# A change to a kernel

A Trainium2 kernel in raw Bass. Each change is traced through the code before it is run; then its result is given, and at the end why.

## The inputs

From the reference program:

~~~python
kernel_name = 'mk_xattn_ffn_d4_seqx_r8_10d64e'
~~~

The reference program's inputs, by name, type and shape:

~~~text
x: float32 [4, 256, 256]
ctx_1024: float32 [4, 256, 128]
fside_BxSx2_0: float32 [4, 256, 2]
L0_xattn_in_proj_w: float32 [256, 128]
L0_xattn_conv_w: float32 [256, 1, 4]
L0_xattn_conv_b: float32 [256]
L0_xattn_x_proj_w: float32 [40, 256]
L0_xattn_dt_proj_w: float32 [256, 8]
L0_xattn_dt_proj_b: float32 [256]
L0_xattn_A_log: float32 [256, 16]
L0_xattn_D: float32 [256]
L0_ffn_gate_w: float32 [8, 256]
L0_ffn_w1: float32 [8, 128, 256]
L0_ffn_w2: float32 [8, 256, 128]
L0_ffn_w3: float32 [8, 128, 256]
L0_ffn_sw1: float32 [128, 256]
L0_ffn_sw2: float32 [256, 128]
L0_ffn_sw3: float32 [128, 256]
L1_xattn_Wq: float32 [256, 256]
L1_xattn_Wkv: float32 [128, 512]
L1_xattn_Wout: float32 [256, 256]
L1_xattn_bout: float32 [256]
L1_ffn_w_fc: float32 [1024, 256]
L1_ffn_w_proj: float32 [256, 1024]
L2_xattn_Wq: float32 [128, 128]
L2_xattn_bq: float32 [128]
L2_xattn_Wk: float32 [128, 128]
L2_xattn_bk: float32 [128]
L2_ffn_norm1_w: float32 [256]
L2_ffn_norm2_w: float32 [256]
L2_ffn_wq: float32 [256, 2048]
L2_ffn_wk: float32 [256, 512]
L2_ffn_wv: float32 [256, 512]
L2_ffn_wo: float32 [2048, 256]
L2_ffn_gate_w: float32 [256, 8]
L2_ffn_w1: float32 [8, 256, 512]
L2_ffn_w3: float32 [8, 256, 512]
L2_ffn_w2: float32 [8, 512, 256]
L3_xattn_Wq: float32 [256, 2048]
L3_xattn_Wk: float32 [128, 2048]
L3_xattn_Wv: float32 [128, 2048]
L3_xattn_Wo: float32 [2048, 256]
L3_xattn_gq: float32 [128]
L3_xattn_gk: float32 [128]
L3_ffn_gate_w: float32 [64, 256]
L3_ffn_mask_up_w: float32 [8, 256, 8]
L3_ffn_gate_proj_w: float32 [8, 176, 256]
L3_ffn_up_proj_w: float32 [8, 176, 256]
L3_ffn_down_proj_w: float32 [8, 256, 176]
L3_ffn_inv_map: int32 [8, 8]
~~~

## The kernel

This version passes the check below. Parts that the changes do not touch are left out, as marked.

~~~python
from contextlib import ExitStack
import concourse.bass as bass
import numpy as np
from concourse import mybir
ALU = mybir.AluOpType
ACT = mybir.ActivationFunctionType
AX = mybir.AxisListType
F32 = mybir.dt.float32
BF16 = mybir.dt.bfloat16
I32 = mybir.dt.int32
U32 = mybir.dt.uint32
P = 128
B, S, D, C = 4, 256, 256, 128
TOK = B * S
NT = TOK // P
KD = D // P
HALF = 512
# ... lines 18 to 20 left out
class Steps:
    def __init__(self, eng, sem):
        self.eng, self.sem, self.base, self.n = eng, sem, 0, 0
    def __call__(self, ins):
        ins.then_inc(self.sem, 1)
        self.n += 1
        self.eng.wait_ge(self.sem, self.base + self.n)
    def enter(self, turn, per_turn):
        self.outer, self.per_turn = self.base + self.n, per_turn
        self.base, self.n = turn * per_turn + self.outer, 0
    def leave(self, turns):
        assert self.n == self.per_turn, (self.n, self.per_turn)
        self.base, self.n = self.outer + turns * self.per_turn, 0
# ... lines 34 to 54 left out
class Room:
    def __init__(self, tensor, size):
        self.tensor, self.size, self.at = tensor, size, 0
    def take(self, *shape, dt=F32, rows=P):
        n = int(np.prod(shape))
        words = n if dt in (F32, I32, U32) else (n + 1) // 2
        a = self.tensor[0:rows, self.at:self.at + words]
        self.at += words
        assert self.at <= self.size, (self.at, self.size)
        if dt != F32:
            a = a.bitcast(dt)
        names = " ".join(f"d{i}" for i in range(len(shape)))
# ... lines 67 to 80 stand in the diff
    step(pool.tensor_tensor(out, v, minus_half, ALU.pow))
    step(pool.tensor_tensor(h, v, minus_half, ALU.mult))
    for _ in range(1):
        step(pool.tensor_tensor(t1, out, out, ALU.mult))
        step(pool.tensor_tensor(t1, t1, h, ALU.mult))
        step(pool.tensor_tensor(t1, t1, three_halves, ALU.add))
# ... lines 87 to 95 left out
def setup(g):
    s = g.sem
    def sync(sp):
        x_t = g.d["x"].rearrange("(i p) d -> p i d", p=P)
        for h in range(2):
            sp.dma_start(g.X[:, 4 * h:4 * h + 4, :], x_t[:, 4 * h:4 * h + 4, :]).then_inc(s["x_in"], 16)
        sp.dma_start(g.CT, g.d["ctxT"]).then_inc(s["ctx_in"], 16)
    def tensor(pe):
        pe.wait_ge(s["ident"], 3)
    def gpsimd(pool):
        pool.memset(g.ident, 0.0).then_inc(s["ident"], 1)
        pool.wait_ge(s["ident"], 1)
        pool.affine_select(out=g.ident, in_=g.ident, compare_op=ALU.not_equal, fill=1.0, base=0,
                           pattern=[[-1, P]], channel_multiplier=1).then_inc(s["ident"], 1)
        pool.wait_ge(s["ident"], 2)
        pool.tensor_copy(g.identb, g.ident).then_inc(s["ident"], 1)
# ... lines 112 to 115 left out
    return dict(sync=sync, gpsimd=gpsimd, tensor=tensor)
def after_layer(g):
    count = g.done_count
    def wait(eng):
        if count:
            eng.wait_ge(g.sem["layer_done"], count)
    return {name: wait for name in ENGINES}
def recycle(g):
    s = g.sem
    def gpsimd(pool):
# ... lines 126 to 136 stand in the diff
            dve.wait_ge(s["x_in"], 32)
        for i in range(NT):
            ins = dve.bn_stats(out=g.stats[:, i, :], in_=src[:, i, :])
        step(ins)
# ... lines 141 to 179 stand in the diff
    NS, E2, DR, TAPS = 16, 2, 8, 4
    ra = g.roomA
    ra.at = 0
    g.roomB.at = 0
    rb = g.roomB
# ... lines 185 to 200 left out
    A = ra.take(E2 * NS)
# ... lines 202 to 209 left out
    def sync(sp):
        for a, name in ((w_in, "m_in"), (small, "m_small"), (w_xp, "m_xp"), (w_dt, "m_dt")):
            sp.dma_start(a, d[name]).then_inc(s["m_weights"], 16)
# ... lines 213 to 292 left out
        act.activation(y_flat, x_flat, ACT.Tanh, scale=0.5).then_inc(s["m_thz"], 1)
# ... lines 294 to 298 left out
        act.activation(e, e, ACT.Exp, scale=-1.0).then_inc(s["m_e"], 1)
# ... lines 300 to 313 left out
    def vector(dve):
        step = g.dve_steps
# ... lines 316 to 390 left out
        for b in range(4):
            dve.wait_ge(s["m_back"], b + 1)
            xs = g.X[:, 2 * b:2 * b + 2, :].rearrange("p i d -> p (i d)")
            dve.tensor_tensor(xs, xs, g.bank(b), ALU.add).then_inc(s["layer_done"], 1)
    def gpsimd(pool):
        pool.memset(zeros, 0.0).then_inc(s["m_zeros"], 1)
        pool.wait_ge(s["m_zeros"], 1)
        for r in range(3):
            pool.tensor_copy(sel[32 * r:32 * r + 32], g.ident[32 * r:32 * r + 32, 32 * r:32 * r + 32]
                             .unsqueeze(2).to_broadcast([2 * NS, 2 * NS, P])).then_inc(s["m_sel"], 1)
            pool.wait_ge(s["m_sel"], r + 1)
        with pool.Fori(0, NS) as n:
            pool.wait_ge(s["m_scanned"], n * 2 + 4)
            pool.wait_ge(s["m_c_copied"], n + 1)
# ... lines 405 to 411 stand in the diff
    E = 8
    soft = scores == "softmax"
    def tensor_logits(pe):
        pe.wait_ge(s["xt_ready"], r.xt_done)
# ... lines 416 to 432 left out
    def scalar(act):
        logits = g.ps[:, 3 * HALF:3 * HALF + NT * E]
        if not soft:
            act.wait_ge(s[pre + "logits"], 1)
            act.activation(r.a, logits, ACT.Exp, scale=-1.0).then_inc(s[pre + "exp"], 1)
        else:
            act.wait_ge(s[pre + "shift"], 1)
            act.activation(r.b, r.b, ACT.Exp).then_inc(s[pre + "exp"], 1)
        for k in range(2 * E):
            act.wait_ge(s[pre + "cb_psum"], k + 1)
            act.copy(r.cb[:, k // 2, (k % 2) * HALF:(k % 2 + 1) * HALF], g.bank(k % 2)).then_inc(s[pre + "cb"], 1)
    def vector(dve):
        step = g.dve_steps
        logits = g.ps[:, 3 * HALF:3 * HALF + NT * E]
        t3 = lambda a: a.rearrange("p (t e) -> p t e", e=E)
        pair = [P, NT, E, E]
# ... lines 449 to 486 left out
    room = g.roomA
    room.at = 0
# ... lines 489 to 491 left out
    wroom.at = g.weights_at
# ... lines 493 to 495 left out
    g.weights_at = wroom.at
    def sync(sp):
        sp.dma_start(w_gate, d["f0_gate"]).then_inc(s["f0_weights"], 16)
        for kt in range(KD):
            sp.dma_start(w_up[:, kt], d["f0_up"][:, kt]).then_inc(s["f0_weights"], 16)
        sp.dma_start(w_down, d["f0_down"]).then_inc(s["f0_weights"], 16)
# ... lines 502 to 526 left out
    def scalar(act):
        for half in range(2):
            for e in range(E):
                q = (half * E + e) % 2
                act.wait_ge(s["f0_gc"], half * E + e + 1)
                act.activation(th[:, q], gc[:, q], ACT.Tanh, scale=0.5).then_inc(s["f0_th"], 1)
    def vector(dve):
        step = g.dve_steps
# ... lines 535 to 554 left out
            dve.tensor_tensor(x4, x4, sums, ALU.add).then_inc(s["layer_done"], 1)
# ... lines 556 to 561 left out
    base = g.done_count
    g.done_count += 2
    head = norm(g)
    r.xt_done = g.xt_done
    ranked = router(g, s, "f0_", w_gate, r, "sigmoid", early=lambda pe: up(pe, 0, 0))
    return [dict(sync=sync, vector=credits)] + head + [dict(tensor=weights_in)] + ranked + [
        dict(tensor=tensor, scalar=scalar, vector=vector)]
def attn1(g):
    s, d = g.sem, g.d
    H, HD, SLOT, PARTS, ROWS = 32, 8, 64, 6, 51
    HP = H // 2
    Q_SLOTS, K_SLOTS = (4, 2, 5), (5, 1, 4)
    room = g.roomA
    room.at = 0
    aug = [room.take(NT, H, SLOT, dt=BF16) for _ in range(2)]
    spent = Room(g.roomB.tensor, 8000)
    tr = [room.take(HP, S, dt=BF16), spent.take(HP, S, dt=BF16)]
    trD = [room.take(HP, S, dt=BF16), spent.take(HP, S, dt=BF16)]
    V = room.take(NT, H, HD + 1)
# ... lines 581 to 584 left out
    w.at = g.weights_at
    w_q, w_kv, w_out = w.take(KD, D), w.take(2 * D), w.take(KD, D)
    bias = w.take(D)
    pos = w.take(NT, 2)
    g.weights_at = w.at
# ... lines 590 to 592 left out
    t1, t2 = w.take(H, HD), w.take(H, HD)
# ... lines 594 to 602 left out
    def sync(sp):
        for a, name in ((w_q, "a1_q"), (w_kv, "a1_kv"), (w_out, "a1_out"), (pos, "a1_pos")):
            sp.dma_start(a, d[name]).then_inc(s["a1_weights"], 16)
        sp.dma_start(bias, d["a1_bias"].partition_broadcast(P)).then_inc(s["a1_weights"], 16)
        sp.dma_start(raw8[:, 0:KD * 4 * D], d["f1_fc"].rearrange("p k n -> p (k n)")).then_inc(s["f1_weights"], 16)
        sp.dma_start(raw8[:, KD * 4 * D:], d["f1_proj"].rearrange("p f n -> p (f n)")).then_inc(s["f1_weights"], 16)
    def tensor(pe):
# ... lines 610 to 662 left out
            def weigh(hp):
                if hp == 0:
                    pe.wait_ge(s["a1_o_read"], t + 1)
                    pe.wait_ge(s["a1_vb"], t + 1)
                pe.wait_ge(s["a1_exp"], t * HP + hp + 1)
                for m in range(2):
                    h = 2 * hp + m
                    for kt in range(2):
                        ins = pe.matmul(g.ps[32 * (h % 4):32 * (h % 4) + HD + 1, 4 * HALF + (h // 4) * S:4 * HALF + (h // 4 + 1) * S],
                                        Vb[:, kt, h, :], PT[:, hp % 2, m, kt, :], start=(kt == 0), stop=(kt == 1))
                ins.then_inc(s["a1_pv"], 1)
# ... lines 674 to 712 left out
        for bank in range(4):
            kt, t0 = bank // 2, 4 * (bank % 2)
# ... lines 715 to 724 left out
    def scalar(act):
# ... lines 726 to 728 left out
        for u in range(2 * NT + 1):
# ... lines 730 to 737 left out
            if u:
# ... lines 739 to 742 left out
                act.copy(a[:, :, second:second + HD], res[:, (u - 1) % 2]).then_inc(s["a1_p2"], 1)
                first = (Q_SLOTS, K_SLOTS)[which][0] * HD
                src = a[:, :, first:first + HD].unsqueeze(2).to_broadcast([P, H, 2, HD])
                if which:
                    dst = a[:, :, 0:4 * HD].rearrange("p h (a b c) -> p h a b c", a=2, b=2)[:, :, :, 0, :]
                else:
                    dst = a[:, :, 0:2 * HD].rearrange("p h (a c) -> p h a c", a=2)
                act.copy(dst, src).then_inc(s["a1_dup1"], 1)
        act.sem_inc(s["a1_tr"], 2)
        act.wait_ge(s["a1_proj_read"], 2 * NT)
        def turn(t, D, A):
            def copies(k):
                which, r = (1, 0, 0)[k // 4], k % 4
                act.wait_ge(s["a1_tr_psum"], (t + 1) * 12 + k + 1)
                dst = (trD if k >= 8 else tr)[which][:, 8 * (r % 2):8 * (r % 2) + 8, (r // 2) * P:(r // 2 + 1) * P]
                act.copy(dst, g.bank(k % 2).bitcast(BF16).rearrange("p (h t) -> p h t", t=P)).then_inc(s["a1_tr"], 1)
            if D:
                act.wait_ge(s["a1_pv"], t * HP + 2)
                act.copy(Vb, V[:, tile_of(t, 0, 2), :, :]).then_inc(s["a1_vb"], 1)
            if D and A:
                act.wait_ge(s["a1_kd"], t + 1)
            for hp in range(HP):
# ... lines 765 to 767 left out
                if D:
                    act.wait_ge(s["a1_tsc"], t * HP + hp + 1)
                    act.wait_ge(s["a1_pv"], t * HP + hp + 1)
                    act.activation(PT[:, hp % 2].rearrange("p m k q -> p (m k q)"), g.ps[:, 2 * HALF:4 * HALF], ACT.Exp,
                                   scale=float(HD) ** -0.5).then_inc(s["a1_exp"], 1)
            if D:
                act.wait_ge(s["a1_pv"], t * HP + HP + 2)
                act.copy(ot.rearrange("p g q -> p (g q)"), g.ps[:, 4 * HALF:8 * HALF]).then_inc(s["a1_ot"], 1)
# ... lines 776 to 779 left out
        with act.Fori(0, B - 1) as b:
            turn(b, True, True)
        turn(B - 1, True, False)
        for bank in range(4):
            act.wait_ge(s["a1_at_psum"], bank + 1)
# ... lines 785 to 792 stand in the diff
            pool.wait_ge(s["a1_aug"], u + 1)
            pool.tensor_copy(a[:, :, 3 * HD:4 * HD], a[:, :, c:c + HD]).then_inc(s["a1_dup2"], 1)
        pool.wait_ge(s["f1_wmax"], 1)
        pool.partition_all_reduce(f1.allmax[:, 1:3], f1.amax[:, 1:3], P, bass.bass_isa.ReduceOp.max).then_inc(s["f1_allmax"], 1)
    def vector(dve):
        step = g.dve_steps
# ... lines 799 to 818 left out
        dve.wait_ge(s["a1_ones"], 3)
# ... lines 820 to 853 left out
        def turn(t, D, A):
            if D:
                part = bass.ds(t * TOK, TOK) if not isinstance(t, int) else slice(t * TOK, (t + 1) * TOK)
                inv = f1.inv_w[:, bass.ds(t, 1)] if not isinstance(t, int) else f1.inv_w[:, t:t + 1]
                step(quantise(dve, step, w8[:, part], raw8[:, part], inv, tmp[:, 0:TOK], tmp[:, TOK:]))
            if A:
                for hp in range(HP):
                    dve.wait_ge(s["a1_nat"], (t + 1) * HP + hp + 1)
                    scores = g.ps[:, 0:2 * HALF].rearrange("p (m q k) -> p m q k", m=2, k=S)
                    dve.tensor_reduce(maxneg[:, :, 2 * hp:2 * hp + 2].rearrange("p q m -> p m q"), scores, AX.X, ALU.max,
                                      negate=True).then_inc(s["a1_max_read"], 1)
# ... lines 865 to 901 left out
        for k in range(4):
            xs = g.X[:, 2 * k:2 * k + 2, :]
            dve.wait_ge(s["a1_out"], k + 1)
            step(dve.tensor_tensor(xs, xs, g.bank(4 + k).rearrange("p (i d) -> p i d", d=D), ALU.add))
            dve.tensor_tensor(xs, xs, bias.unsqueeze(1).to_broadcast([P, 2, D]), ALU.add).then_inc(s["layer_done"], 1)
    head = norm(g)
    xt_done = g.xt_done
# ... lines 909 to 922 stand in the diff
    h8 = room.take(F, TOK, dt=BF16)
# ... lines 924 to 930 stand in the diff
        pool.wait_ge(s["f1_hm"], 1)
        pool.partition_all_reduce(allmax[:, 3:4], hm, P, bass.bass_isa.ReduceOp.max).then_inc(s["f1_allmax"], 1)
    def tensor(pe):
        for half in range(2):
            pe.wait_ge(s["f1_x8"], half + 1)
            for kt in range(KD):
                for t in range(4):
                    ins = pe.transpose(g.bank(2 * half + kt).bitcast(BF16)[:, t * P:(t + 1) * P],
# ... lines 939 to 944 stand in the diff
                pe.wait_ge(s["f1_relu"], f + 1)
                for half in range(2):
                    for kt in range(KD):
# ... lines 948 to 953 stand in the diff
                pe.wait_ge(s["f1_zeroed"], 1)
                for bank in range(4):
                    pe.matmul(g.bank(bank), g.identb, zeros, start=True, stop=True)
            for i in range(NT):
                ins = pe.matmul(g.ps[:, i * D:(i + 1) * D], h8[:, f, i * P:(i + 1) * P], w8_pr[:, f, :],
# ... lines 959 to 964 stand in the diff
                act.wait_ge(s["f1_x8t_psum"], 2 * half + kt + 1)
                act.copy(x8T[:, kt, half * HALF:(half + 1) * HALF], g.bank(2 * half + kt).bitcast(BF16)[:, 0:HALF])\
                   .then_inc(s["f1_x8t"], 1)
        act.wait_ge(s["f1_prod"], 1)
        act.sem_inc(s["f1_relu"], 2)
        with act.Fori(0, F // 2) as it:
            for q in range(2):
                f = it * 2 + q
                act.wait_ge(s["f1_h_psum"], f + 1)
                act.activation(hT[:, bass.ds(f, 1), :].rearrange("p f t -> p (f t)"),
                               g.ps[:, (4 + 2 * q) * HALF:(6 + 2 * q) * HALF], ACT.Relu, scale=prod[:, 0:1]).then_inc(s["f1_relu"], 1)
        act.wait_ge(s["f1_prod"], 2)
        for f in range(F):
            if f >= 4:
                act.wait_ge(s["f1_h8"], f - 3)
# ... lines 980 to 985 stand in the diff
        dve.wait_ge(s["f1_allmax"], 2)
        step(dve.tensor_scalar(scale[:, 0:1], allmax[:, 0:1], 1 / FP8_MAX, 1e-6, ALU.mult, ALU.max))
        step(dve.reciprocal(inv[:, 0:1], scale[:, 0:1]))
# ... lines 989 to 994 left out
        dve.tensor_tensor(prod[:, 0:1], scale[:, 0:1], scale[:, 1:2], ALU.mult).then_inc(s["f1_prod"], 1)
        for f in range(F):
            dve.wait_ge(s["f1_relu"], f + 3)
            ins = dve.tensor_reduce(hmax[:, f:f + 1], hT[:, f, :], AX.X, ALU.max)
        step(ins)
        dve.tensor_reduce(hm, hmax, AX.X, ALU.max).then_inc(s["f1_hm"], 1)
        dve.wait_ge(s["f1_allmax"], 3)
        step(dve.tensor_tensor(allmax[:, 3:4], allmax[:, 3:4], allmax[:, 3:4], ALU.mult))
        step(dve.tensor_scalar(scale[:, 3:4], allmax[:, 3:4], 1 / FP8_MAX, 1e-6, ALU.mult, ALU.max))
# ... lines 1004 to 1117 stand in the diff
    KV, HQ, HD = 4, 4, P
    SCALE = float(HD) ** -0.5
    NU = HQ * B
    room = g.roomA
    room.at = 0
    g.XR = room.take(NT, D)
    qT, kT, V = room.take(HQ, TOK), room.take(TOK), room.take(NT, P)
    OT = room.take(HQ, TOK)
# ... lines 1126 to 1128 left out
    gain, mask = g.late.take(2), room.take(P, dt=BF16)
    top, total, inv = room.take(3, 2), room.take(3, 2), room.take(3, 2)
    slots = g.late.take(2, ATTN3_WORDS)
    g.attn3_end = room.at
    def parts(q):
        w, at = slots[:, q], 0
# ... lines 1135 to 1139 left out
    def sync(sp):
        for a, name in ((gain, "a3_gain"), (cos, "a3_cos"), (sin, "a3_sin")):
            sp.dma_start(a, d[name]).then_inc(s["a3_small"], 16)
        with sp.Fori(0, KV // 2) as it:
            for q in range(2):
                sp.wait_ge(s["a3_turn"], it * 2 + q + 1)
                sp.dma_start(slots[:, q], d["a3_w"][bass.ds(it * 2 + q, 1), :, :].rearrange("a p n -> (a p) n"))\
                  .then_inc(s[f"a3_w{q}"], 16)
    def gpsimd(pool):
# ... lines 1149 to 1152 left out
        with pool.Fori(0, KV) as kv:
            for r in range(5):
                dst = kT if r == 0 else qT[:, r - 1, :]
                pool.wait_ge(s["a3_turned"], kv * 5 + r + 1)
                pool.tensor_tensor(dst, ra[:, r % 2], rb[:, r % 2], ALU.add).then_inc(s["a3_rope"], 1)
    def tensor(pe):
        pe.wait_ge(s["a3_mask"], 2)
        pe.wait_ge(s["xt_ready"], xt_done)
# ... lines 1161 to 1203 left out
                def weigh(u):
                    b = u % B
                    bank = g.bank(4 + u % 2)
                    if u == 0:
                        pe.wait_ge(s["a3_proj_read"], kv * 6 + 5)
                    pe.wait_ge(s["a3_pt"], kv * NU + u + 1)
                    if u >= 2:
                        pe.wait_ge(s["a3_ot"], kv * NU + u - 1)
                    pe.matmul(bank[:, 0:S], V[:, 2 * b, :], PT[:, u % 2, 0:S], start=True, stop=False)
                    pe.matmul(bank[:, P:S], V[:, 2 * b + 1, :], PT[:, u % 2, S:3 * P], start=False, stop=True)\
                      .then_inc(s["a3_pv"], 1)
# ... lines 1215 to 1232 left out
    def scalar(act):
        with act.Fori(0, KV) as kv:
# ... lines 1235 to 1245 left out
            def exps(u):
# ... lines 1247 to 1249 left out
                for qt, (a, b) in enumerate(((0, P), (P, 3 * P))):
                    ins = act.activation(Pn[:, u % 3, a:b], g.bank(u % 3)[:, a:b], ACT.Exp, scale=SCALE,
                                         bias=top[:, u % 3, qt:qt + 1], accum_out=total[:, u % 3, qt:qt + 1])
# ... lines 1253 to 1263 left out
    def vector(dve):
        step = g.dve_steps
# ... lines 1266 to 1268 left out
        with dve.Fori(0, KV) as kv:
# ... lines 1270 to 1281 left out
            def maxima(u):
# ... lines 1283 to 1286 left out
                dve.tensor_scalar(top[:, u % 3, :], top[:, u % 3, :], SCALE, None, ALU.mult).then_inc(s["a3_top"], 1)
# ... lines 1288 to 1293 left out
            def keep(u):
                h, b = u // B, u % B
                dve.wait_ge(s["a3_pv"], kv * NU + u + 1)
                dve.tensor_copy(OT[:, h, b * S:(b + 1) * S], g.bank(4 + u % 2, S)).then_inc(s["a3_ot"], 1)
# ... lines 1298 to 1308 left out
            for k in range(4):
                dve.wait_ge(s["a3_out"], kv * 4 + k + 1)
                xs = g.XN[:, 2 * k:2 * k + 2, :].rearrange("p i d -> p (i d)")
                ins = dve.tensor_tensor(xs, xs, g.bank(6 + k % 2), ALU.add)
                ins.then_inc(s["a3_added"], 1)
            dve.wait_ge(s["a3_added"], kv * 4 + 5)
            dve.sem_inc(s["a3_turn"], 1)
            step.leave(KV)
    def credits(dve):
        dve.sem_inc(s["a3_turn"], 2)
        dve.sem_inc(s["a3_added"], 1)
        dve.sem_inc(s["a3_rope"], 1)
    head = norm(g, transposed=False) + norm(g, src=g.XN, dst=g.XR, rms=True, gain=gain)
    xt_done = g.xt_done
    loads = dict(sync=sync, gpsimd=gpsimd, scalar=lambda act: act.wait_ge(s["a3_small"], 48),
                 vector=credits)
    return [loads] + head + [dict(tensor=tensor, scalar=scalar, vector=vector)]
MOE3_WORDS = KD * 8 * P + 4 * D
MOE3_BLOCKS = (2 * TOK + 8 * (P - 1)) // P
def moe3(g):
    s, d = g.sem, g.d
    E, F, NB = 8, 4, MOE3_BLOCKS
    WB = 4
    GROUPS = (0, 1, 3, 8, 15, NB)
    room = g.roomA
    room.at = NT * D
    gain, w_gate = g.late.take(2), g.late.take(KD, E)
# ... lines 1336 to 1346 left out
    over, blocks, base, ends = room.take(E, E), room.take(E), room.take(E), room.take(E)
# ... lines 1348 to 1353 left out
    again.at = rows_at
# ... lines 1355 to 1357 left out
    kept.at = max(g.attn3_end, room.at)
    first, ones = kept.take(P, dt=BF16), kept.take(P, dt=BF16)
    steps_of, none = kept.take(E + NB), kept.take(D)
    xs = g.nc.dram_tensor("m3_rows", [NB * P, D], F32).ap()
# ... lines 1362 to 1365 left out
    def sync(sp):
        sp.dma_start(gain, d["m3_gain"]).then_inc(s["m3_small"], 16)
        sp.dma_start(w_gate, d["m3_gate"]).then_inc(s["m3_small"], 16)
# ... lines 1369 to 1466 left out
    def scalar(act):
# ... lines 1468 to 1470 left out
        def rows_in(b):
# ... lines 1472 to 1474 left out
            for kt in range(KD):
                act.activation(xT[:, b % 2, kt, :], g.bank(b % 2)[:, kt * P:(kt + 1) * P], ACT.Copy,
                               scale=gain[:, kt:kt + 1]).then_inc(s["m3_xt"], 1)
# ... lines 1478 to 1490 left out
    def vector(dve):
        step = g.dve_steps
        pair = [P, NT, E, E]
# ... lines 1494 to 1518 left out
        before = g.ps[:, 2 * HALF:2 * HALF + NT * E].rearrange("p (t e) -> p t e", e=E)
# ... lines 1520 to 1530 left out
        dve.tensor_scalar(table, table_e, float(E - 1), None, ALU.min).then_inc(s["m3_table"], 1)
# ... lines 1532 to 1550 left out
        for i in range(NT):
            dve.wait_ge(s[f"m3_got{i}"], 32)
            step(dve.scalar_tensor_tensor(g.X[:, i, :], got[:, 0, i, :], weight[:, 0, i:i + 1], g.X[:, i, :],
                                          ALU.mult, ALU.add))
            ins = dve.scalar_tensor_tensor(g.X[:, i, :], got[:, 1, i, :], weight[:, 1, i:i + 1], g.X[:, i, :],
                                           ALU.mult, ALU.add)
            if i % 2 == 1:
                ins.then_inc(s["layer_done"], 1)
    g.done_count += 4
    head = norm(g, src=g.XN, dst=g.XR, rms=True, gain=gain)
    xt_done = g.xt_done
    early = dict(sync=sync, gpsimd=gpsimd, scalar=lambda act: act.wait_ge(s["m3_small"], 32))
    return [early] + head + [dict(tensor=tensor, scalar=scalar, vector=vector)]
A4_QKV, A4_O = KD * P + 2 * P, D
def attn4(g):
    s, d = g.sem, g.d
    H, HD = 16, P
    SCALE = float(HD) ** -0.5
    room = g.roomA
    room.at = 0
    norm_k, norm_q = room.take(2, NT, P), room.take(2, NT, P)
    kT, qT, V, OT = (room.take(2, TOK) for _ in range(4))
    sq = room.take(2, NT, P)
    Pn, PT = room.take(3, 2, S), room.take(2, 2, S)
    top, total, inv = room.take(3, 2), room.take(3, 2), room.take(3, 2)
# ... lines 1576 to 1580 left out
    PAIRS = ((0, 1), (6, 7))
# ... lines 1582 to 1587 left out
    def sync(sp):
        sp.dma_start(gains, d["a4_gains"]).then_inc(s["a4_small"], 16)
        def heads(n):
            for q in range(2):
                sp.wait_ge(s["a4_v_psum"], n * 2 + q + 1)
                sp.dma_start(w_qkv[:, q], d["a4_qkv"][bass.ds(n * 2 + q, 1), :, :].rearrange("a p n -> (a p) n"))\
                  .then_inc(s[f"a4_wqkv{q}"], 16)
        def outs(n):
            sp.wait_ge(s["a4_out"], n * 4 + 1)
            sp.dma_start(w_o, d["a4_o"][bass.ds(n, 1), :, :].rearrange("a p n -> (a p) n")
                         .rearrange("p (q n) -> p q n", q=2)).then_inc(s["a4_wo"], 16)
        heads(0)
        with sp.Fori(0, H // 2 - 1) as it:
            heads(it + 1)
            outs(it)
        outs(H // 2 - 1)
# ... lines 1604 to 1676 left out
            def weigh(n):
                q, b = n // B, n % B
                if b == 0:
                    pe.wait_ge(s["a4_v"], t * 2 + q + 1)
                pe.wait_ge(s["a4_pt"], t * 8 + n + 1)
                if n:
                    pe.wait_ge(s["a4_ot"], t * 8 + n)
                for kt in range(2):
                    ins = pe.matmul(g.bank(5, S), V[:, q, (2 * b + kt) * P:(2 * b + kt + 1) * P], PT[:, n % 2, kt, :],
                                    start=(kt == 0), stop=(kt == 1))
                ins.then_inc(s["a4_pv"], 1)
# ... lines 1688 to 1761 left out
        step = Steps(pool, s["a4_pool_steps"])
# ... lines 1763 to 1776 left out
        step = g.dve_steps
# ... lines 1778 to 1826 left out
        dve.sem_inc(s["layer_done"], 1)
# ... lines 1828 to 1834 left out
    head = norm(g)
    xt_done = g.xt_done
# ... lines 1837 to 1841 left out
def ffn5(g):
# ... lines 1843 to 1845 left out
    ROWS = (REST, P)
    room = g.roomA
    room.at = 0
# ... lines 1849 to 1868 left out
    def sync(sp):
        sp.dma_start(w_gate, d["f5_gate"]).then_inc(s["f5_small"], 16)
        sp.dma_start(first_mu, d["f5_mu0"]).then_inc(s["f5_small"], 16)
        sp.dma_start(idx_i, d["f5_inv"].partition_broadcast(E)).then_inc(s["f5_small"], 16)
        with sp.Fori(0, G // 2) as it:
            for q in range(2):
                sp.wait_ge(s["f5_down"], (it * 2 + q + 1) * NU)
                sp.dma_start(slots[:, q], d["f5_w"][bass.ds(it * 2 + q, 1), :, :].rearrange("a p n -> (a p) n"))\
                  .then_inc(s[f"f5_w{q}"], 16)
# ... lines 1878 to 1912 left out
        for kt in range(KD):
# ... lines 1914 to 1951 left out
    def scalar(act):
        act.wait_ge(s["f5_shifted"], 1)
        flat2 = lambda a: a.rearrange("p a b -> p (a b)")
        act.activation(flat2(sc), flat2(sc), ACT.Exp).then_inc(s["f5_exp"], 1)
        act.wait_ge(s["f5_weT_psum"], 1)
        act.copy(weT, g.ps[0:E, 0:TOK]).then_inc(s["f5_weT"], 1)
        def spread(k):
            act.wait_ge(s["f5_cb_psum"], k + 1)
            act.copy(cb[:, k // 2, (k % 2) * HALF:(k % 2 + 1) * HALF], g.bank(6 + k % 2)).then_inc(s["f5_cb"], 1)
        for k in range(4):
            spread(k)
        act.wait_ge(s["f5_shifted"], 2)
        act.activation(flat2(soft), flat2(soft), ACT.Exp).then_inc(s["f5_exp"], 1)
        for k in range(4, 2 * G):
            spread(k)
        act.wait_ge(s["f5_softT_psum"], 1)
        act.copy(softT, g.ps[0:E, 0:TOK]).then_inc(s["f5_softT"], 1)
        with act.Fori(0, G) as n:
            for u in range(NU):
                act.wait_ge(s["f5_up_psum"], n * NU + u + 1)
                act.wait_ge(s["f5_h"], n * NU + u + 1)
                m = ROWS[u % 2]
                act.activation(th[0:m, u % 2], g.bank(4 + 2 * (u % 2), rows=m), ACT.Tanh, scale=0.5).then_inc(s["f5_th"], 1)
    def gpsimd(pool):
        pool.iota(row.bitcast(I32), [[0, 1]], base=0, channel_multiplier=1).then_inc(s["f5_row"], 1)
    def vector(dve):
        step = g.dve_steps
# ... lines 1979 to 2024 left out
        for kt in range(KD):
# ... lines 2026 to 2051 left out
        for k in range(4):
            xs = g.X[:, 2 * k:2 * k + 2, :].rearrange("p i d -> p (i d)")
            dve.tensor_tensor(xs, xs, g.bank(k), ALU.add).then_inc(s["layer_done"], 1)
    def credits(dve):
        dve.sem_inc(s["f5_down"], 2 * NU)
    g.done_count += 4
    head = norm(g)
    xt_done = g.xt_done
    return [dict(sync=sync, vector=credits)] + head + [dict(gpsimd=gpsimd, tensor=tensor, scalar=scalar, vector=vector)]
LAYERS = (mamba, ffn0, attn1, ffn1, attn2, recycle, attn3, moe3, attn4, ffn5,)
# ... lines 2062 to 2068 stand in the diff
        own = sb("own", 2 * NT * D + KD * TOK + TOK + P + P // 2 + 240)
        g.X = own.take(NT, D)
        g.XN = own.take(NT, D)
        g.XT = own.take(KD, TOK)
        g.CT = own.take(TOK)
        g.ident = own.take(P)
        g.identb = own.take(P, dt=BF16)
        g.stats = own.take(NT, 6)
        g.before = own.take(8, 8)
        g.mv = own.take(NT, 2)
        g.f1 = Bundle()
        g.f1.amax, g.f1.allmax, g.f1.scale, g.f1.inv, g.f1.inv_w = (own.take(4) for _ in range(5))
        g.var, g.rstd, g.t8a, g.t8b = (own.take(NT) for _ in range(4))
        g.roomA = sb("roomA", 25600)
        g.roomB = sb("roomB", 18900)
        g.late = Room(g.roomB.tensor, 18900)
        g.late2 = Room(g.roomB.tensor, 18900)
        g.late2.at = 11600
        psum = ctx.enter_context(nc.psum_tensor("psum", [P, 8 * HALF], F32))
        g.ps = psum
        g.bank = lambda b, n=HALF, rows=P: psum[0:rows, b * HALF:b * HALF + n]
        g.dve_steps = Steps(nc.vector, g.sem["dve_steps"])
        g.done_count = 0
        g.weights_at = 1200
# ... lines 2093 to 2095 left out
        def finish_sync(sp):
            sp.wait_ge(g.sem["layer_done"], g.done_count)
            sp.dma_start(out.rearrange("(i p) d -> p i d", p=P), g.X).then_inc(g.sem["out_stored"], 16)
            sp.wait_ge(g.sem["out_stored"], 16)
        parts.append(dict(sync=finish_sync))
        block = ctx.enter_context(nc.Block())
        @block.sync
        def _(sp):
# ... lines 2104 to 2107 left out
        def _(act):
# ... lines 2109 to 2112 left out
        def _(dve):
# ... lines 2114 to 2117 left out
        def _(pool):
# ... lines 2119 to 2122 left out
        def _(pe):
# ... lines 2124 to 2198 left out
~~~

## The check

Each version is built for the chip and then run in the instruction-level simulator with its race detector on. The run must end, and the outputs must be finite and agree with the reference within bounds. A version can fail by a data race, a semaphore race, a deadlock, NaN or inf, wrong values, a read of memory that it has not written, or a refusal by the build. The simulator fills memory that was never written with NaN and refuses most reads of bytes that still belong to an earlier tile. The race detector takes semaphore waits and drains, with what follows from them, as order. Queue order serves between TensorE's matmuls and transposes, except in the row-tile case below; on another engine it does not order a compute instruction's write after an earlier compute instruction's read, whatever the distance. It also counts as data races, when nothing orders them, two engines on one PSUM bank and 32-partition quadrant, reads included; two matmuls from different row tiles of one tiling mode into one bank and quadrant; and two Pool instructions in which different Q7 cores both read or both write the same 16 partitions, the cores being counted from each operand's start partition. A wait on an engine's compute instruction covers its earlier compute instructions. Most reads of SBUF or PSUM bytes last written under another tensor's name are refused, padding included.

## Change 1, to the kernel above

~~~diff
--- before.py
+++ after.py
@@ -67,14 +67,6 @@
         if len(shape) == 1:
             return a
         return a.rearrange(f"p ({names}) -> p {names}", **{f"d{i}": shape[i] for i in range(1, len(shape))})
-def rsqrt_steps(dve, step, out, v, t1, t2, eps, src=None):
-    step(dve.tensor_scalar(v, v if src is None else src, eps, None, ALU.add))
-    step(dve.tensor_scalar(out.bitcast(I32), v.bitcast(I32), -0.5, float(0x5F3759DF), ALU.mult, ALU.add))
-    for _ in range(3):
-        step(dve.tensor_tensor(t1, out, out, ALU.mult))
-        step(dve.scalar_tensor_tensor(t2, t1, -0.5, v, ALU.mult, ALU.mult))
-        step(dve.scalar_tensor_tensor(out, t2, 1.5, out, ALU.add, ALU.mult))
-RSQRT_STEPS = 11
 def rsqrt_steps_pool(pool, step, out, v, t1, h, consts):
     minus_half, three_halves, eps = (consts[:, k] for k in range(3))
     step(pool.tensor_tensor(v, v, eps, ALU.add))
@@ -126,11 +118,28 @@
         pool.sem_clear(s.numbers)
         pool.sem_inc(s["recycled"], 1)
     return [dict(gpsimd=gpsimd)] + [{name: lambda eng: eng.wait_ge(s["recycled"], 1)} for name in ENGINES]
-def norm(g, transposed=True, src=None, dst=None, rms=False, gain=None):
+def rsqrt_two(dve, step, out, v, t1, t2, eps, src):
+    K = 3 / 8
+    step(dve.tensor_scalar(v, src, eps, None, ALU.add))
+    step(dve.tensor_scalar(out.bitcast(I32), v.bitcast(I32), -0.5, float(0x5F3759DF), ALU.mult, ALU.add))
+    step(dve.tensor_tensor(t1, out, out, ALU.mult))
+    step(dve.tensor_tensor(t2, t1, v, ALU.mult))
+    step(dve.scalar_tensor_tensor(t1, t2, -10 / 3, t2, ALU.add, ALU.mult))
+    step(dve.scalar_tensor_tensor(out, t1, 5.0, out, ALU.add, ALU.mult))
+    step(dve.tensor_tensor(t1, out, out, ALU.mult))
+    step(dve.scalar_tensor_tensor(t2, t1, -0.5 * K ** 3, v, ALU.mult, ALU.mult))
+    return dve.scalar_tensor_tensor(out, t2, 1.5 * K, out, ALU.add, ALU.mult)
+def norm(g, transposed=True, src=None, dst=None, rms=False, gain=None, alone=False):
     s, n = g.sem, g.n_norm
     g.n_norm += 1
     src = g.X if src is None else src
     dst = g.XN if dst is None else dst
+    OWN = NT if alone else 5
+    own0, tail0 = g.n_own, g.n_tail
+    g.n_own += OWN
+    g.n_tail += NT - OWN
+    g_tr = g.n_xt
+    eps = 1e-5
     def vector(dve):
         step = g.dve_steps
         if n == 0:
@@ -141,39 +150,68 @@
         for i in range(NT):
             ins = dve.bn_aggr(out=g.mv[:, i, :], in_=g.stats[:, i, :])
         step(ins)
+        mean, var = g.mv[:, :, 0], g.mv[:, :, 1]
         if rms:
-            step(dve.tensor_tensor(g.t8a, g.mv[:, :, 0], g.mv[:, :, 0], ALU.mult))
-            step(dve.tensor_tensor(g.var, g.mv[:, :, 1], g.t8a, ALU.add))
-        rsqrt_steps(dve, step, g.rstd, g.var, g.t8a, g.t8b, 1e-5, src=None if rms else g.mv[:, :, 1])
-        for i in range(NT):
+            step(dve.tensor_tensor(g.t8a, mean, mean, ALU.mult))
+            step(dve.tensor_tensor(g.var, var, g.t8a, ALU.add))
+        ins = rsqrt_two(dve, step, g.rstd, g.var, g.t8a, g.t8b, eps, g.var if rms else var)
+        if rms or alone:
+            ins.then_inc(s["norm_rstd"], 1)
+            dve.wait_ge(s["norm_rstd"], n + 1)
+        else:
+            step(ins)
+            dve.scalar_tensor_tensor(g.t8b, mean, -1.0, g.rstd, ALU.mult, ALU.mult).then_inc(s["norm_rstd"], 1)
+        for i in range(OWN):
             if rms:
                 ins = dve.tensor_scalar(dst[:, i, :], src[:, i, :], g.rstd[:, i:i + 1], None, ALU.mult)
             else:
-                ins = dve.tensor_scalar(dst[:, i, :], src[:, i, :], g.mv[:, i, 0:1], g.rstd[:, i:i + 1],
+                ins = dve.tensor_scalar(dst[:, i, :], src[:, i, :], mean[:, i:i + 1], g.rstd[:, i:i + 1],
                                         ALU.subtract, ALU.mult)
             ins.then_inc(s["norm_ready"], 1)
-        dve.wait_ge(s["norm_ready"], NT * (n + 1))
+        if transposed:
+            for k in (1, 3):
+                dve.wait_ge(s["xt_psum"], 4 * g_tr + k + 1)
+                xt = xt_at(k)
+                if gain is None:
+                    ins = dve.tensor_copy(xt, g.bank(k))
+                else:
+                    ins = dve.tensor_scalar(xt, g.bank(k), gain[:, k % 2:k % 2 + 1], None, ALU.mult)
+                ins.then_inc(s["xt_first" if k == 1 else "xt_ready"], 1)
+        dve.wait_ge(s["norm_ready"], own0 + OWN)
+        dve.wait_ge(s["norm_tail"], tail0 + NT - OWN)
+    def xt_at(k):
+        return g.XT[:, k % 2, (k // 2) * HALF:(k // 2 + 1) * HALF]
     def tensor(pe):
-        for bank in range(4):
-            kt, t0 = bank // 2, 4 * (bank % 2)
-            pe.wait_ge(s["norm_ready"], NT * n + t0 + 4)
+        for k in range(4):
+            kt, t0 = k % 2, 4 * (k // 2)
+            pe.wait_ge(s["norm_ready"], own0 + (4 if t0 == 0 else OWN))
+            if t0:
+                pe.wait_ge(s["norm_tail"], tail0 + NT - OWN)
             for t in range(4):
-                ins = pe.transpose(g.bank(bank)[:, t * P:(t + 1) * P], dst[:, t0 + t, kt * P:(kt + 1) * P], g.ident)
+                ins = pe.transpose(g.bank(k)[:, t * P:(t + 1) * P], dst[:, t0 + t, kt * P:(kt + 1) * P], g.ident)
             ins.then_inc(s["xt_psum"], 1)
     def scalar(act):
-        for bank in range(4):
-            act.wait_ge(s["xt_psum"], 4 * g_tr + bank + 1)
-            xt = g.XT[:, bank // 2, (bank % 2) * HALF:(bank % 2 + 1) * HALF]
-            if gain is None:
-                ins = act.copy(xt, g.bank(bank))
+        act.wait_ge(s["norm_rstd"], n + 1)
+        for i in range(OWN, NT):
+            if rms:
+                ins = act.activation(dst[:, i, :], src[:, i, :], ACT.Copy, scale=g.rstd[:, i:i + 1])
             else:
-                ins = act.activation(xt, g.bank(bank), ACT.Copy, scale=gain[:, bank // 2:bank // 2 + 1])
-            ins.then_inc(s["xt_ready"], 1)
+                ins = act.activation(dst[:, i, :], src[:, i, :], ACT.Identity, scale=g.rstd[:, i:i + 1], bias=g.t8b[:, i:i + 1])
+            ins.then_inc(s["norm_tail"], 1)
+        if transposed:
+            for k in (0, 2):
+                act.wait_ge(s["xt_psum"], 4 * g_tr + k + 1)
+                if gain is None:
+                    ins = act.copy(xt_at(k), g.bank(k))
+                else:
+                    ins = act.activation(xt_at(k), g.bank(k), ACT.Copy, scale=gain[:, k % 2:k % 2 + 1])
+                ins.then_inc(s["xt_first" if k == 0 else "xt_ready"], 1)
+    if alone:
+        return dict(vector=vector)
     if not transposed:
-        return [dict(vector=vector)]
-    g_tr = g.n_xt
+        return [dict(vector=vector, scalar=scalar)]
     g.n_xt += 1
-    g.xt_done = 4 * g.n_xt
+    g.xt_done = 2 * g.n_xt
     return [dict(vector=vector, tensor=tensor, scalar=scalar)]
 def mamba(g):
     s, d = g.sem, g.d
@@ -405,7 +443,7 @@
             pool.wait_ge(s["m_added1"], n + 1)
             pool.tensor_tensor(hC[:, 1, :], h[:, 1, :], c_all, ALU.mult).then_inc(s["m_hc1"], 1)
     g.done_count += 4
-    gate_norm = norm(g, transposed=False)[0]["vector"]
+    gate_norm = norm(g, transposed=False, alone=True)["vector"]
     return [dict(sync=sync, gpsimd=gpsimd)] + [
         dict(tensor=tensor, scalar=scalar, vector=vector)]
 def router(g, s, pre, w_gate, r, scores, early=lambda pe: None):
@@ -785,8 +823,10 @@
             act.copy(g.XT[:, bank // 2, (bank % 2) * HALF:(bank % 2 + 1) * HALF], g.bank(bank)).then_inc(s["a1_at"], 1)
     def gpsimd(pool):
         pool.memset(V[:, :, :, HD:], 1.0).then_inc(s["a1_ones"], 1)
-        pool.memset(aug[0][:, :, :, PARTS * HD:], 0.0).then_inc(s["a1_ones"], 1)
-        pool.memset(aug[1][:, :, :, PARTS * HD:], 1.0).then_inc(s["a1_ones"], 1)
+        pair_of_ones = 1.0 + 0x3F80 * 2.0 ** -23
+        for a, pair in ((aug[0], 0.0), (aug[1], pair_of_ones)):
+            words = a.rearrange("p t h c -> p (t h c)").bitcast(F32).rearrange("p (t h c) -> p t h c", t=NT, h=H)
+            pool.memset(words[:, :, :, PARTS * HD // 2:], pair).then_inc(s["a1_ones"], 1)
         for u in range(2 * NT):
             a = aug[u % 2][:, u // 2]
             c = (Q_SLOTS, K_SLOTS)[u % 2][1] * HD
@@ -909,14 +949,15 @@
     g.done_count += 4
     return [dict(sync=sync, gpsimd=gpsimd)] + head + [dict(tensor=tensor, scalar=scalar, vector=vector)]
 def ffn1(g):
-    s = g.sem
+    s, d = g.sem, g.d
     F = 4 * D // P
     f1 = g.f1
     amax, allmax, scale, inv = f1.amax, f1.allmax, f1.scale, f1.inv
     room = g.roomA
     room.at = 0
     hT = room.take(F, TOK)
-    tmp1, tmp2 = room.take(4, TOK), room.take(4, TOK)
+    tmp1, tmp2 = room.take(4, TOK), room.take(2, TOK)
+    x_at = room.at
     x8, x8T = room.take(NT, D, dt=BF16), room.take(KD, TOK, dt=BF16)
     w8_fc = g.f1_w8[:, 0:KD * 4 * D].rearrange("p (k n) -> p k n", k=KD)
     w8_pr = g.f1_w8[:, KD * 4 * D:].rearrange("p (f n) -> p f n", f=F)
@@ -924,7 +965,33 @@
     hmax = room.take(F)
     hm, prod = room.take(1), room.take(2)
     zeros = room.take(HALF, dt=BF16)
+    qT, kT = room.take(TOK), room.take(TOK)
+    prob = room.take(NT, S)
+    top, total, t_inv = room.take(NT), room.take(NT), room.take(NT)
+    spent = Room(room.tensor, x_at + 2 * TOK)
+    spent.at = x_at
+    g.a2_attT = attT = spent.take(B, 2, S)
+    w = g.roomB
+    w.at = g.weights_at
+    w_qk, bias = w.take(2, C), w.take(2)
+    g.weights_at = w.at
     flat = lambda a: a.rearrange("p a b -> p (a b)")
+    def sync(sp):
+        sp.dma_start(w_qk, d["a2_qk"]).then_inc(s["a2_weights"], 16)
+        sp.dma_start(bias, d["a2_bias"]).then_inc(s["a2_weights"], 16)
+    def tensor_qk(pe):
+        pe.wait_ge(s["a2_weights"], 32)
+        for k in range(4):
+            pe.matmul(g.bank(4 + k), w_qk[:, k // 2, :], g.CT[:, (k % 2) * HALF:(k % 2 + 1) * HALF],
+                      start=True, stop=True).then_inc(s["a2_qk_psum"], 1)
+    def scalar_qk(act):
+        act.wait_ge(s["a2_weights"], 32)
+        for k in range(4):
+            act.wait_ge(s["a2_qk_psum"], k + 1)
+            act.activation((qT, kT)[k // 2][:, (k % 2) * HALF:(k % 2 + 1) * HALF], g.bank(4 + k), ACT.Identity,
+                           bias=bias[:, k // 2:k // 2 + 1]).then_inc(s["a2_qk"], 1)
+    def energy(i, n=1):
+        return g.ps[:, 4 * HALF + i * S:4 * HALF + (i + n) * S]
     def gpsimd(pool):
         pool.wait_ge(s["f1_amax"], 1)
         pool.partition_all_reduce(allmax[:, 0:1], amax[:, 0:1], P, bass.bass_isa.ReduceOp.max).then_inc(s["f1_allmax"], 1)
@@ -939,6 +1006,7 @@
                                        x8[:, 4 * half + t, kt * P:(kt + 1) * P], g.identb)
                 ins.then_inc(s["f1_x8t_psum"], 1)
         pe.wait_ge(s["f1_x8t"], 4)
+        pe.wait_ge(s["a2_qk"], 4)
         with pe.Fori(0, F // 2) as it:
             for q in range(2):
                 f = it * 2 + q
@@ -948,6 +1016,12 @@
                         ins = pe.matmul(g.bank(4 + 2 * q + half), w8_fc[:, kt, bass.ds(f * P, P)],
                                         x8T[:, kt, half * HALF:(half + 1) * HALF], start=(kt == 0), stop=(kt == KD - 1))
                 ins.then_inc(s["f1_h_psum"], 1)
+        pe.wait_ge(s["f1_relu"], F + 2)
+        for i in range(NT):
+            b = i // 2
+            ins = pe.matmul(energy(i), qT[:, i * P:(i + 1) * P], kT[:, b * S:(b + 1) * S], start=True, stop=True)
+            if i % 4 == 3:
+                ins.then_inc(s["a2_energy"], 1)
         for f in range(F):
             pe.wait_ge(s["f1_h8"], f + 1)
             if f == 0:
@@ -959,6 +1033,13 @@
                                 start=False, stop=False, skip_group_check=True)
                 if f == F - 1 and i % 2:
                     ins.then_inc(s["f1_out"], 1)
+        for b in range(B):
+            pe.wait_ge(s["a2_prob"], 2 * b + 2)
+            for nt in range(2):
+                for t in range(2):
+                    ins = pe.transpose(g.bank(4 + b)[:, nt * S + t * P:nt * S + (t + 1) * P],
+                                       prob[:, 2 * b + t, nt * P:(nt + 1) * P], g.ident)
+            ins.then_inc(s["a2_tr"], 1)
     def scalar(act):
         for half in range(2):
             for kt in range(KD):
@@ -980,6 +1061,17 @@
             act.activation(tmp1[:, f % 4], hT[:, f, :], ACT.Square).then_inc(s["f1_squared"], 1)
             act.wait_ge(s["f1_squared"], f + 1)
             act.activation(tmp1[:, f % 4], tmp1[:, f % 4], ACT.Copy, scale=inv[:, 3:4]).then_inc(s["f1_scaled"], 1)
+            if f >= 3:
+                for i in ((0, 1), (2, 3), (4, 5), (6,), (7,))[f - 3]:
+                    act.wait_ge(s["a2_top"], i // 4 + 1)
+                    act.activation(prob[:, i, :], energy(i), ACT.Exp, bias=top[:, i:i + 1],
+                                   accum_out=total[:, i:i + 1]).then_inc(s["a2_exp"], 1)
+        act.wait_ge(s["a2_inv"], 1)
+        for i in range(NT):
+            act.activation(prob[:, i, :], prob[:, i, :], ACT.Copy, scale=t_inv[:, i:i + 1]).then_inc(s["a2_prob"], 1)
+        for b in range(B):
+            act.wait_ge(s["a2_tr"], b + 1)
+            act.copy(attT[:, b].rearrange("p n l -> p (n l)"), g.bank(4 + b)).then_inc(s["a2_attT"], 1)
     def vector(dve):
         step = g.dve_steps
         dve.tensor_reduce(amax[:, 0:1], flat(g.XN), AX.X, ALU.max, apply_absolute_value=True).then_inc(s["f1_amax"], 1)
@@ -1004,114 +1096,49 @@
         step(dve.reciprocal(inv[:, 3:4], scale[:, 3:4]))
         step(dve.tensor_tensor(prod[:, 1:2], scale[:, 2:3], scale[:, 3:4], ALU.mult))
         dve.sem_inc(s["f1_prod"], 1)
+        for k in range(2):
+            dve.wait_ge(s["a2_energy"], k + 1)
+            dve.tensor_reduce(top[:, 4 * k:4 * k + 4], energy(4 * k, 4).rearrange("p (i l) -> p i l", l=S), AX.X, ALU.max,
+                              negate=True).then_inc(s["a2_top"], 1)
         for f in range(F):
-            t1, t2 = tmp1[:, f % 4], tmp2[:, f % 4]
+            t1, t2 = tmp1[:, f % 4], tmp2[:, f % 2]
             dve.wait_ge(s["f1_scaled"], f + 1)
             step(dve.tensor_scalar(t2.bitcast(U32), t1.bitcast(U32), 0x7F800000, None, ALU.bitwise_and))
             step(dve.tensor_scalar(t2, t2, LOW, 1.5 * 2 ** 20, ALU.max, ALU.mult))
             step(dve.tensor_tensor(t1, t1, t2, ALU.add))
             dve.tensor_tensor(h8[:, f, :], t1, t2, ALU.subtract).then_inc(s["f1_h8"], 1)
+        dve.wait_ge(s["a2_exp"], NT)
+        dve.reciprocal(t_inv, total).then_inc(s["a2_inv"], 1)
         for k in range(4):
             dve.wait_ge(s["f1_out"], k + 1)
             xs = g.X[:, 2 * k:2 * k + 2, :].rearrange("p i d -> p (i d)")
             ins = dve.scalar_tensor_tensor(xs, g.bank(k), prod[:, 1:2], xs, ALU.mult, ALU.add)
         ins.then_inc(s["layer_done"], 1)
     g.done_count += 1
-    return norm(g, transposed=False) + [
+    return [dict(sync=sync, tensor=tensor_qk, scalar=scalar_qk)] + norm(g, transposed=False) + [
         dict(gpsimd=gpsimd, tensor=tensor, scalar=scalar, vector=vector)]
 def attn2(g):
-    s, d = g.sem, g.d
-    room = g.roomA
-    room.at = 0
-    qT, kT = room.take(TOK), room.take(TOK)
-    prob = room.take(2, 2, S)
-    attT = room.take(2, 2, S)
-    top, total, inv = room.take(NT), room.take(NT), room.take(NT)
-    w = g.roomB
-    w.at = g.weights_at
-    w_qk, bias = w.take(2, C), w.take(2)
-    g.weights_at = w.at
-    def sync(sp):
-        sp.dma_start(w_qk, d["a2_qk"]).then_inc(s["a2_weights"], 16)
-        sp.dma_start(bias, d["a2_bias"]).then_inc(s["a2_weights"], 16)
+    s, attT = g.sem, g.a2_attT
     def tensor(pe):
-        pe.wait_ge(s["a2_weights"], 32)
-        for k in range(4):
-            pe.matmul(g.bank(4 + k), w_qk[:, k // 2, :], g.CT[:, (k % 2) * HALF:(k % 2 + 1) * HALF],
-                      start=True, stop=True).then_inc(s["a2_qk_psum"], 1)
-    def tensor2(pe):
-        pe.wait_ge(s["xt_ready"], xt_done)
-        pe.wait_ge(s["a2_qk"], 4)
-        def energies(b):
-            if b:
-                pe.wait_ge(s["a2_exp"], 2 * b)
-            for t in range(2):
-                i = 2 * b + t
-                pe.matmul(g.bank(t, S), qT[:, i * P:(i + 1) * P], kT[:, b * S:(b + 1) * S],
-                          start=True, stop=True).then_inc(s["a2_energy"], 1)
-        energies(0)
+        pe.wait_ge(s["a2_attT"], B)
+        for i in range(NT):
+            b = i // 2
+            if i % 4 == 0:
+                pe.wait_ge(s[("xt_first", "xt_ready")[i // 4]], xt_done)
+            for kt in range(2):
+                ins = pe.matmul(g.ps[:, 4 * HALF + i * S:4 * HALF + (i + 1) * S], g.XT[:, kt, i * P:(i + 1) * P], attT[:, b, kt, :],
+                                start=(kt == 0), stop=(kt == 1))
+            if i % 2:
+                ins.then_inc(s["a2_out"], 1)
+    def vector(dve):
         for b in range(B):
-            if b + 1 < B:
-                energies(b + 1)
-            if b:
-                pe.wait_ge(s["a2_attT"], b)
-            pe.wait_ge(s["a2_prob"], 2 * b + 2)
-            for nt in range(2):
-                for t in range(2):
-                    ins = pe.transpose(g.bank(2 + nt)[:, t * P:(t + 1) * P], prob[:, b % 2, t, nt * P:(nt + 1) * P], g.ident)
-            ins.then_inc(s["a2_tr"], 1)
-            pe.wait_ge(s["a2_attT"], b + 1)
-            for lt in range(2):
-                i = 2 * b + lt
-                bank = 4 + 2 * (b % 2) + lt
-                if b >= 2:
-                    pe.wait_ge(s["layer_done"], base + i - 3)
-                for kt in range(2):
-                    ins = pe.matmul(g.bank(bank, S), g.XT[:, kt, i * P:(i + 1) * P], attT[:, b % 2, kt, :],
-                                    start=(kt == 0), stop=(kt == 1))
-                ins.then_inc(s["a2_out"], 1)
-    def scalar(act):
-        for k in range(4):
-            act.wait_ge(s["a2_qk_psum"], k + 1)
-            act.activation((qT, kT)[k // 2][:, (k % 2) * HALF:(k % 2 + 1) * HALF], g.bank(4 + k), ACT.Identity,
-                           bias=bias[:, k // 2:k // 2 + 1]).then_inc(s["a2_qk"], 1)
-    def scalar2(act):
-        for i in range(NT):
-            b, t = i // 2, i % 2
-            act.wait_ge(s["a2_top"], i + 1)
-            if b >= 2:
-                act.wait_ge(s["a2_tr"], b - 1)
-            act.activation(prob[:, b % 2, t, :], g.bank(t, S), ACT.Exp, bias=top[:, i:i + 1],
-                           accum_out=total[:, i:i + 1]).then_inc(s["a2_exp"], 1)
-    def vector(dve):
-        step = g.dve_steps
-        def weigh(i):
-            dve.wait_ge(s["a2_exp"], i + 1)
-            step(dve.reciprocal(inv[:, i:i + 1], total[:, i:i + 1]))
-            p = prob[:, (i // 2) % 2, i % 2, :]
-            dve.tensor_scalar(p, p, inv[:, i:i + 1], None, ALU.mult).then_inc(s["a2_prob"], 1)
-        def finish(b):
-            dve.wait_ge(s["a2_tr"], b + 1)
-            for nt in range(2):
-                ins = dve.tensor_copy(attT[:, b % 2, nt, :], g.bank(2 + nt, S))
-            ins.then_inc(s["a2_attT"], 1)
-            for lt in range(2):
-                i = 2 * b + lt
-                dve.wait_ge(s["a2_out"], i + 1)
-                dve.tensor_tensor(g.X[:, i, :], g.X[:, i, :], g.bank(4 + 2 * (b % 2) + lt, S), ALU.add).then_inc(s["layer_done"], 1)
-        for b in range(B):
-            for t in range(2):
-                i = 2 * b + t
-                dve.wait_ge(s["a2_energy"], i + 1)
-                dve.tensor_reduce(top[:, i:i + 1], g.bank(t, S), AX.X, ALU.max, negate=True).then_inc(s["a2_top"], 1)
-            weigh(2 * b)
-            weigh(2 * b + 1)
-            finish(b)
-    base = g.done_count
-    g.done_count += NT
+            dve.wait_ge(s["a2_out"], b + 1)
+            xs = g.X[:, 2 * b:2 * b + 2, :].rearrange("p i d -> p (i d)")
+            dve.tensor_tensor(xs, xs, g.bank(4 + b), ALU.add).then_inc(s["layer_done"], 1)
+    g.done_count += B
     head = norm(g)
     xt_done = g.xt_done
-    return [dict(sync=sync, tensor=tensor, scalar=scalar)] + head + [dict(tensor=tensor2, scalar=scalar2, vector=vector)]
+    return head + [dict(tensor=tensor, vector=vector)]
 ATTN3_WORDS = KD * 4 * P + 2 * KD * P + 4 * D
 def attn3(g):
     s, d = g.sem, g.d
@@ -2062,7 +2089,7 @@
 def program(nc, d, out, layers):
     with ExitStack() as ctx:
         g = Bundle()
-        g.nc, g.d, g.n_norm, g.n_xt = nc, d, 0, 0
+        g.nc, g.d, g.n_norm, g.n_xt, g.n_own, g.n_tail = nc, d, 0, 0, 0, 0
         g.sem = Semaphores(lambda name: ctx.enter_context(nc.semaphore(name)))
         def sb(name, words):
             return Room(ctx.enter_context(nc.sbuf_tensor(name, [P, words], F32)), words)
~~~

### Trace

1. The hunks, in order.
   - `rsqrt_steps` and `RSQRT_STEPS` go.
   - `rsqrt_two` is added. `norm` gets `alone`, new semaphores `norm_rstd`, `norm_tail` and `xt_first`, tiles 5 to 7 normalised by ACT, and XT quarters k = 1, 3 copied by DVE.
   - mamba's gate norm uses `alone=True`.
   - attn1's two memsets of `aug` go through an F32 view.
   - ffn1 gains attn2's projections, energies (banks 4 to 7), softmax and `attT`. `tmp2` shrinks to 2 slots.
   - attn2 keeps only its output matmuls and adds. `done_count` grows by B.
   - `program` starts `n_own` and `n_tail` at 0.

2. Removed helper. The printed text has no other caller of `rsqrt_steps`. Left-out lines could name `RSQRT_STEPS`; nothing printed shows it.

3. Arithmetic of `rsqrt_two`. With u = y²v, `t1` is u² - 10/3·u, and `out` becomes y(5 - 10/3·u + u²), which is 8/3 of the third-order step y(15 - 10u + 3u²)/8. With K = 3/8 the scaled value is y/K. Then `t2` is -0.5·K·u, and (t2 + 1.5K)·y/K = y(1.5 - 0.5u). The result is right. Every intermediate goes through `step`; the last is returned for the caller to signal.

4. `norm` counters. For the gate norm n = 0 and OWN = 8: `norm_ready` reaches 8 and the tail target is 0, which is met at once. An ordinary first norm after it has own0 = 8, tail0 = 0: DVE brings `norm_ready` to 13, ACT brings `norm_tail` to 3. PE waits 12 for t0 = 0, then 13 and 3 for t0 = 4. `norm_rstd` rises by one per norm and ACT waits n + 1. ACT never waits for the gate norm's value, but a higher value covers it.

5. Is `g.t8b` overwritten while ACT reads it as a bias? The next norm's DVE code follows `dve.wait_ge(s["norm_tail"], tail0 + NT - OWN)`, so ACT is done with both `rstd` and `t8b`. In the non-rms form `step(ins)` finishes `rstd` before `t8b` is made, and the increment rides on the latter. Closed.

6. Consumers of XT. `xt_done = 2 * g.n_xt`; `xt_ready` gets one from ACT (k = 2) and one from DVE (k = 3). Each follows that engine's own k = 0 or k = 1 copy, so `xt_ready` at the total covers all four quarters. DVE reads banks 1 and 3, ACT reads 0 and 2; no bank is shared, and PE moves to the next bank only.

7. New operand on DVE: `gain`. The DVE branch is `dve.tensor_scalar(xt, g.bank(k), gain[:, k % 2:k % 2 + 1], None, ALU.mult)`. Before the change only ACT read `gain`, and the layers guard it with `scalar=lambda act: act.wait_ge(...)`. Who orders DVE behind the DMA that writes it? Two layers pass a gain.

8. attn3. `loads` has ACT wait `a3_small` ≥ 48; its vector part is `credits`, with no wait. Its head holds two norms. In the first, ACT waits `a3_small` before its three tail activations, and DVE ends with the wait on `norm_tail`. So DVE enters the second norm already behind the DMA, through ACT. The read of `gain` there is ordered.

9. moe3. `sp.dma_start(gain, d["m3_gain"]).then_inc(s["m3_small"], 16)` writes the gain, and `early` is `dict(sync=sync, gpsimd=gpsimd, scalar=... wait_ge(s["m3_small"], 32))`: no vector or tensor entry. Its head is a single rms norm. DVE's waits before k = 1 are these: `dve_steps` (its own), `norm_rstd` (its own, since rms), and `xt_psum` at 4·g_tr + 2.
   - That `xt_psum` comes from PE, which for k = 0, 1 has t0 = 0 and waits only `norm_ready` ≥ own0 + 4, from DVE itself. `if t0:` skips `norm_tail`.
   - ACT's tail, the only printed thing behind `m3_small`, enters PE's order only at k = 2. So k = 3 is ordered and k = 1 is not.
   - Could an earlier wait cover it? The attn3 body on DVE waits on `a3_*` semaphores, none raised by the `m3_small` DMA. The layer wait is on `layer_done`, raised by compute.
   - Could the issuing queue help? The Trainium skill's DMA page states that a reader must wait for the full completion count and that completions are not ordered per issuing engine. An earlier `a3_w` completion therefore says nothing about `m3_gain`.

   The gpsimd body is left out, but no printed DVE or PE wait before k = 1 depends on Pool. DVE's read of `gain[:, 1:2]` at k = 1 is unordered with the DMA's write, whatever the actual timing.

10. attn1's memsets. 1 + 0x3F80·2⁻²³ has the bits 0x3F803F80, two bf16 ones. Word offset 48 / 2 = 24 of 32 matches columns 48 to 63. The count of `a1_ones` stays 3.

11. ffn1 space. 8192 + 4096 + 2048 = 14336 words = `x_at`; x8 and x8T bring 16384, h8 20480, hmax, hm and prod 20491, zeros 20747, qT and kT 22795, prob 24843, the three vectors 24867, below 25600. `attT` takes 2048 words over x8/x8T, exactly its limit, after all of PE's reads of x8T. `w_qk` now loads during ffn1; whether the `f1_w8` region meets it lies in lines left out.

12. ffn1 order. PE waits `a2_qk` ≥ 4 before reusing banks 4 to 7, and `f1_relu` ≥ 10 before the energies. DVE's first max reads banks 4 and 5 after `a2_energy` 1, while PE fills 6 and 7. ACT's exps wait `a2_top`. The rescale waits `a2_inv`, which follows all 8 exps. Transposes into bank 4 + b wait `a2_prob` 2b + 2. The energies do not depend on `f1_h8`, so ACT's wait there makes no cycle.

13. `tmp2` with 2 slots: at f = 2 DVE rewrites slot 0, read by the subtract of f = 0. The steps of f = 1 are later DVE instructions already waited for, so that read is covered.

14. attn2: PE waits `a2_attT` ≥ 4, then `xt_first` for i = 0 and `xt_ready` for i = 4. Four `a2_out` and four `layer_done` match `done_count += B`.

15. Weighing: the arithmetic, counts and softmax move hold up. The moe3 read of `gain` by DVE at k = 1 lacks any order behind its DMA on every schedule, although the data would probably have landed. The race detector is the expected first failure; the unseen weight placement is only a possible fault.

Verdict before the run: it fails with a data race (chance of passing: 6 in 100).

### Result

The version failed with a data race.

~~~text
RaceCondition: Single-core race (core 0)
READ(roomB) without proper synchronization with prior op WRITE(roomB) that updates twice_used_0 to 16, but this READ only waited on twice_used_0 >= 0 since its last clear or decrement (64 increments before that are not counted). The prior op is SDMA packets on HWDGE queue of SP (qSPDynamicHW) engines 0,1,2,3,4,5,6,7,8,9,10,11,12,13,14,15 (#27 on engine 0).
Prior Instruction I-116 :  SP DMACopy wait:S[layer_done]>=15 out=[dt.float32@roomB_set+5122:[[18900, 128], [1, 2]]] in=[dt.float32@m3_gain_dram_set:[[2, 128], [1, 2]]] queue=qSPDynamicHW mode=Copy oob_is_err=True cce_op=AluOpType.bypass single_packet=False ant_dge_precooked=True  update:S[twice_used_0]+=16
Current Instruction I-4666 : DVE TensorScalarPtr wait:S[xt_psum]>=18 out=[dt.float32@own_set+5120:[[7600, 128], [1, 512]]] in=[dt.float32@psum_set+512:[[4096, 128], [1, 512]], dt.float32@roomB_set+5123:[[18900, 128], [1, 1]]] op0=AluOpType.mult reverse0=False op1=AluOpType.bypass reverse1=False apply_transpose=False is_tensor_scalar_addr=False is_scalar_tensor_tensor=False is_tensor_tensor_scan=False negate_second_output=False  update:S[xt_first]++1
~~~

## Trying a fix

Step 9 found it: offset 5123 is `gain[:, 1:2]`, inside the two words I-116 loads from `m3_gain` at 5122. I-4666 is the k = 1 `tensor_scalar`, behind only `xt_psum` 18. DVE lacks the `m3_small` wait that ACT has; `early` is its place.

~~~diff
--- before.py
+++ after.py
@@ -1587,5 +1587,6 @@
     head = norm(g, src=g.XN, dst=g.XR, rms=True, gain=gain)
     xt_done = g.xt_done
-    early = dict(sync=sync, gpsimd=gpsimd, scalar=lambda act: act.wait_ge(s["m3_small"], 32))
+    early = dict(sync=sync, gpsimd=gpsimd, scalar=lambda act: act.wait_ge(s["m3_small"], 32),
+                 vector=lambda dve: dve.wait_ge(s["m3_small"], 32))
     return [early] + head + [dict(tensor=tensor, scalar=scalar, vector=vector)]
 A4_QKV, A4_O = KD * P + 2 * P, D
~~~

Both printed loads on `m3_small` add 16, so 32 means that gain and gate have landed before DVE enters moe3's norm. The wait changes no count or space. A cycle is unlikely: SP needs only attn3's `a3_turn` increments, made earlier on DVE, before it issues the loads. attn3's gain is already ordered through ACT. The remaining risk is a later fault in moe3, attn4 or ffn5 that this race hid. Chance of passing: 83 in 100.

The patched version passed the check.

The run confirms the cure on the simulator; the patched version was not run on a chip. The wait gives the missing order. It stands earlier than k = 1 needs, so DVE's statistics and tiles can no longer overlap the two loads. "SP needs only attn3's `a3_turn` increments" is false: I-116 also shows "wait:S[layer_done]>=15". Those 15 precede attn3, so no cycle follows.

## Why change 1 failed

The deciding rule is that of the Trainium skill's DMA page: a reader may count on the data only once the semaphore has the full completion count. A wait made by ACT serves DVE only where something DVE waits for comes after it.

In the passing kernel only ACT read the gain, behind its own wait.

On a chip the read is equally unordered, but SP issues this load before attn3's last turns have finished, so stale data is unlikely; not run.

The trace in hindsight. Step 9 decided it, with k = 3 told apart from k = 1. Step 8's clearing of attn3 also holds: the patched version adds no wait there and passes.

Recounted: ffn1's room ends at 24867 of 25600 words, and step 4's `norm_ready` 13 is right.

Step 2's doubt over `RSQRT_STEPS` and step 11's over the placement of `w_qk` rested on left-out lines. The patched version keeps both changes, so the check has no objection to either. Step 9 set Pool's body aside unseen; the message confirms that nothing there gave an order.

To carry over. When work moves to another engine, list every operand it reads there, small scale vectors included, and follow that engine's own waits back to the DMA that writes each one, separately for each loop trip and each caller.
